# A change to a kernel

A Trainium2 kernel in raw Bass. Each change is traced through the code before it is run; then its result is given, and at the end why.

## The inputs

From the reference program:

~~~python
kernel_name = 'mk_seq_preln_d2_jaxref_r8_545c63'
~~~

The reference program's inputs, by name, type and shape:

~~~text
L0_attn_h_t: float32 [2, 1024, 128]
L0_attn_W_DQ: float32 [128, 32]
L0_attn_b_DQ: float32 [32]
L0_attn_W_UQ: float32 [32, 1024]
L0_attn_b_UQ: float32 [1024]
L0_attn_W_DKV: float32 [128, 32]
L0_attn_b_DKV: float32 [32]
L0_attn_W_UK: float32 [32, 1024]
L0_attn_b_UK: float32 [1024]
L0_attn_W_UV: float32 [32, 1024]
L0_attn_b_UV: float32 [1024]
L0_attn_W_QR: float32 [32, 256]
L0_attn_b_QR: float32 [256]
L0_attn_W_KR: float32 [128, 32]
L0_attn_b_KR: float32 [32]
L0_attn_W_O: float32 [1024, 128]
L0_attn_b_O: float32 [128]
L0_ffn_gate_w: float32 [8, 128]
L0_ffn_expert_gate: float32 [8, 352, 128]
L0_ffn_expert_up: float32 [8, 352, 128]
L0_ffn_expert_down: float32 [8, 128, 352]
L0_ffn_shared_gate: float32 [352, 128]
L0_ffn_shared_up: float32 [352, 128]
L0_ffn_shared_down: float32 [128, 352]
L1_attn_w_qkv: float32 [128, 384]
L1_attn_w_out: float32 [128, 128]
L1_ffn_Wr: float32 [128, 8]
L1_ffn_br: float32 [8]
L1_ffn_W1: float32 [8, 128, 128]
L1_ffn_b1: float32 [8, 128]
L1_ffn_W2: float32 [8, 128, 128]
L1_ffn_b2: float32 [8, 128]
~~~

## The kernel

This version passes the check below. Parts that the changes do not touch are left out, as marked.

~~~python
from contextlib import ExitStack
import numpy as np
import concourse.bass as bass
from concourse import mybir
ALU = mybir.AluOpType
ACT = mybir.ActivationFunctionType
AX_X = mybir.AxisListType.X
F32 = mybir.dt.float32
F32R = mybir.dt.float32r
BF16 = mybir.dt.bfloat16
I32 = mybir.dt.int32
P = 128
D = 128
B, S = 2, 1024
T = B * S
NT = T // P
TS = S // P
CH = 512
NCH = T // CH
TC = CH // P
# ... lines 21 to 27 left out
QH = S // CH
# ... lines 29 to 36 left out
NB = TS * TOPK + E0 - 1
QUAD = 4
NQ = -(-NB // QUAD)
QUADS = [min(QUAD, NB - QUAD * g) for g in range(NQ)]
N_ALL, Q_ALL = B * NB, B * NQ
# ... lines 42 to 44 left out
H1, DH = 16, 8
HG = 4
U1 = B * (H1 // HG)
RS = 32
# ... lines 49 to 89 left out
def maxima1(u):
    tiles = []
    for i0, c in ((0, 0), (TC, 1), (TC, 0)) if u == 0 else ((TC, 1), (TC, 0), (0, 0)):
        if c * TC == i0:
            parts = [((i0, 0, P), (i0 + 2, P, 3 * P)), ((i0 + 1, 0, 2 * P),), ((i0 + 3, 0, CH),)]
        else:
            parts = [((i, 0, CH),) for i in range(i0, i0 + TC)]
        tiles += [(r, c, p) for r in range(HG) for p in parts]
    return tiles
MX1 = [maxima1(u) for u in range(U1)]
MX1_FROM = [{(i0, c): [m[1] == c and m[2][0][0] // TC * TC == i0 for m in MX1[u]].index(True)
             for i0, c in ((TC, 1), (TC, 0), (0, 0))} for u in range(U1)]
MX1_END = [[sum(len(m[2]) for m in MX1[u][:s + 1]) for s in range(len(MX1[u]))] for u in range(U1)]
N_MX1, NMX1 = len(MX1[0]), MX1_END[0][-1]
MX1_SPLIT = [MX1_FROM[u][(0, 0) if half_of(u, 1) == 0 else (TC, 1)] for u in range(U1)]
FIRST_AHEAD = 18
SPLIT1_STEP = (MX1_SPLIT[1] + HG - 1) // HG
def first_slot(u, place):
    if u:
        return MX1_SPLIT[u] + place + 2 * HG
    steps, rest = K1_SPLIT[0] * HG, (K1 - K1_SPLIT[0]) * HG
    if place <= steps:
        return FIRST_AHEAD + (N_MX1 - FIRST_AHEAD) * place // steps
# ... lines 113 to 120 stand in the diff
SHARED_AT = {NB - 1: 2, N_ALL - 1: 3}
SECOND_FRONT = {2: (14, 3), 3: (33, 2)}
EARLY_EXPERTS, LATE_EXPERTS = (0, 3, 6, 7), (1, 2, 4, 5)
RANKS_AT, COUNTS_AT, SLOTS_AT, EXPERTS_AT, SHARES_AT = (0, 1), 2, 3, 4, (5, 6)
# ... lines 125 to 130 left out
        self.sem, self.n = sem, 0
# ... lines 132 to 135 left out
def build(nc, d, out):
    with ExitStack() as ctx:
        def sb(name, shape, dt=F32):
            return ctx.enter_context(nc.sbuf_tensor(name, shape, dt))
        def sem(name):
            return ctx.enter_context(nc.semaphore(name))
        ps = ctx.enter_context(nc.psum_tensor("ps", [P, 8, CH], F32))
# ... lines 143 to 149 stand in the diff
        xn = sb("xn", [P, NT, D])
        xs, ys = ([nc.dram_tensor(f"{n}{b}", (NQ * QUAD * P, D), F32, kind="Internal").ap() for b in range(B)]
                  for n in ("to_experts", "of_experts"))
        xnT = sb("xnT", [P, T])
# ... lines 154 to 169 left out
        v1 = early[:, 0:TS * B * H1 * (DH + 1)].rearrange("p (t b h w) -> p t b h w", t=TS, b=B, h=H1)
# ... lines 171 to 177 left out
        half = sb("half", [P, T])
# ... lines 179 to 184 left out
        key_stack1 = [stacks[:, i * HG * S:(i + 1) * HG * S].rearrange("p (r n) -> p r n", r=HG) for i in range(2)]
        query_stack1 = [cq[:, i * S:(i + 1) * S] for i in range(2)]
        first_stack = sb("first_stack", [P, HG + 1, CH], F32R)
# ... lines 188 to 200 left out
        big = sb("big", [P, 2, TS, B, D])
# ... lines 202 to 219 left out
        cos, sin = (wm[:, 0, 4 * D + i * TS * DH:4 * D + (i + 1) * TS * DH].rearrange("p (t w) -> p t w", t=TS) for i in range(2))
# ... lines 221 to 232 left out
        zero = sb("zero", [P, 1])
        gelu_first = sb("gelu_first", [1, 1])
# ... lines 235 to 250 left out
        x_in = [sem(f"x_in{i}") for i in range(NCH)]
        w0_in, wm_in, w1_in, exp1_in, out_done = map(sem, ("w0_in", "wm_in", "w1_in", "exp1_in", "out_done"))
        proj_in, zmap_in, vo_in = map(sem, ("proj_in", "zmap_in", "vo_in"))
# ... lines 254 to 259 left out
        cq_mm, cq_hi, cq_lo, kv_mm, kv_done, ckv_mm, ckv_done = map(
            sem, ("cq_mm", "cq_hi", "cq_lo", "kv_mm", "kv_done", "ckv_mm", "ckv_done"))
        cq_copied, ctx_T, rden_ok, pair_add, den_mm, bias_add = map(sem, ("rden_ok", "cq_copied", "ctx_T", "pair_add", "den_mm", "bias_add"))
        v_copied, ctx1_T, ctx1_turn = map(sem, ("v_copied", "ctx1_T", "ctx1_turn"))
        v_ones = sem("v_ones")
        z_mm, z_hi, z_lo, mx_neg_ok, mx_ok, mx1_ok = map(sem, ("z_mm", "z_hi", "z_lo", "mx_neg_ok", "mx_ok", "mx1_ok"))
        s_mm, max_done, m_split, m_turn, m_rows = map(sem, ("s_mm", "max_done", "m_split", "m_turn", "m_rows"))
        st_mm, exp_done, pv_mm, ctx_out = map(sem, ("st_mm", "exp_done", "pv_mm", "ctx_out"))
        o_mm, o_add = map(sem, ("o_mm", "o_add"))
        gate_mm, gate_step, gate_exp, gate_sub = map(sem, ("gate_mm", "gate_step", "gate_exp", "gate_sub"))
        chosen_in, count_mm, slot_ok, block_ok = map(sem, ("chosen_in", "count_mm", "slot_ok", "block_ok"))
        xs_zero, scattered = sem("xs_zero"), [sem(f"scattered{b}") for b in range(B)]
        x_load, y_store = ([sem(f"{n}{i}") for i in range(2)] for n in ("x_load", "y_store"))
        x_turn, xs_hi_ok, xs_lo_ok = map(sem, ("x_turn", "xs_hi_ok", "xs_lo_ok"))
        bg_mm, bu_mm, bsilu, bh_done, bh_turn, bh_T, by_mm, by_ok = map(
            sem, ("bg_mm", "bu_mm", "bsilu", "bh_done", "bh_turn", "bh_T", "by_mm", "by_ok"))
# ... lines 276 to 285 stand in the diff
        stage_fixed = sem("stage_fixed")
        s1_mm, max1_done, m1_split, m1_turn, m1_rows = map(
            sem, ("s1_mm", "max1_done", "m1_split", "m1_turn", "m1_rows"))
        st1_mm, masked1, exp1_done, pv1_mm, ctx1_out = map(sem, ("st1_mm", "masked1", "exp1_done", "pv1_mm", "ctx1_out"))
        o1_turn, o1_T, o1_mm, o1_add = map(sem, ("o1_turn", "o1_T", "o1_mm", "o1_add"))
        rt_mm, rt_step, idx_ok, chosen_ok, b2_ok = map(sem, ("rt_mm", "rt_step", "idx_ok", "chosen_ok", "b2_ok"))
        f_mm, gelu_done, y_mm, y_add = map(sem, ("f_mm", "gelu_done", "y_mm", "y_add"))
# ... lines 293 to 295 left out
        def max_bank(u, n):
            return MAX0_BANKS_FIRST[n % 3] if u == 0 else MAX0_BANKS[((u - 1) * NMX0 + n) % 3]
# ... lines 298 to 303 left out
        def half_rows(u, c):
            r0 = HP * DC * ((c + u) % 2)
            return slice(r0, r0 + HP * DC)
        def ctx_rows(pp, i):
            h, c = i // QH, i % QH
# ... lines 309 to 318 stand in the diff
            if u == 0 and i0 < TC:
                return first_stack[:, HG, i0 * P:(i0 + n) * P]
            return query_stack1[u % 2][:, i0 * P:(i0 + n) * P]
# ... lines 322 to 333 left out
        def _(sp):
# ... lines 335 to 350 left out
            for b in range(B):
                rows = xs[b].rearrange("(p r) n -> p (r n)", p=P)
                for c0 in range(0, NQ * QUAD * D, TS * P):
                    w = min(TS * P, NQ * QUAD * D - c0)
                    sp.dma_start(rows[:, c0:c0 + w], nothing[:, 0:w]).then_inc(xs_zero, 16)
            def load(q):
# ... lines 357 to 361 left out
                rows = xs[b][g * QUAD * P:(g + 1) * QUAD * P, :].rearrange("(p k) n -> p (k n)", p=P)[:, 0:QUADS[g] * D]
                sp.dma_start(blocks[:, q % 2].rearrange("p k n -> p (k n)")[:, 0:QUADS[g] * D], rows).then_inc(x_load[q % 2], 16)
            def store(q):
                b, g = q // NQ, q % NQ
                sp.wait_ge(by_ok, b * NB + g * QUAD + QUADS[g])
                rows = ys[b][g * QUAD * P:(g + 1) * QUAD * P, :].rearrange("(p k) n -> p (k n)", p=P)
                sp.dma_start(rows, pt[:, 6 + q % 2, 0:QUAD * D]).then_inc(y_store[q % 2], 16)
# ... lines 369 to 380 left out
            sp.wait_ge(ed_mm, NCH)
            sp.wait_ge(by_mm, N_ALL)
# ... lines 383 to 388 left out
            sp.wait_ge(out_done, 16 * NCH)
        @block.gpsimd
        def _(pool):
# ... lines 392 to 401 left out
            def copy_cq(pp, b, hf):
                cols = slice(hf * CH, (hf + 1) * CH)
                src = cq[0:3 * DC, b * S + hf * CH:b * S + (hf + 1) * CH]
                nc.gpsimd.tensor_copy(query_stack[pp][0:3 * DC, :, cols],
                                      src.unsqueeze(1).broadcast_to([3 * DC, HP, CH])).then_inc(cq_copied, 1)
# ... lines 407 to 431 left out
            def contexts_out(u):
                pool.wait_ge(rden_ok, 4 * (u + 1))
                pool.wait_ge(ctx_T, u + 1)
                for c in range(QH):
# ... lines 436 to 439 left out
                    rows = half_rows(u, c)
# ... lines 441 to 473 left out
            def gather(c, ts=range(TC)):
                b = c // QH
                if c % QH == 0:
                    for i in range(2):
                        pool.wait_ge(y_store[i], 16 * (b + 1) * NQ // 2)
                if c == 1:
                    pool.wait_ge(scattered[1], 16 * TOPK * TS)
                if c == 2:
                    pool.wait_ge(mix_add, TC * TOPK)
                if c == 3:
                    pool.wait_ge(eu_mm, 3 * NCH)
                for t in ts:
                    for k in range(TOPK):
                        i = c % QH * TC + t
                        nc.gpsimd.indirect_dma_start(
                            gathered[c][:, t, k, :], None, ys[b],
                            bass.IndirectOffsetOnAxis(ap=slot_i[:, b, k, i:i + 1], axis=0),
                            ).then_inc(gathered_in[c], 16)
            pool.wait_ge(xs_zero, 16 * B * (-(-NQ * QUAD * D // (TS * P))))
            scatter(0)
            nc.gpsimd.memset(first_stack[:, 0:HG, :].bitcast(F32), 0.0).then_inc(first_zero, 1)
# ... lines 495 to 497 left out
            nc.gpsimd.memset(v1[:, :, :, :, DH:DH + 1], 1.0).then_inc(v_ones, 1)
# ... lines 499 to 501 left out
            def stage_keys(u, pp):
                if u >= 2:
                    pool.wait_ge(stack_turn, u * 4 - 5)
# ... lines 505 to 509 left out
            def stage(u, n, dst, src, cols, ts=slice(0, TS), done=None):
                done = (u + 1) * 8 + 4 * n if done is None else done
                val = src.rearrange("p t b n -> p t (b n)")[:, ts, u * HG * DH:(u + 1) * HG * DH]
                raw = rawqk[:, n, ts].rearrange("p t (h w) -> p t h w", w=DH)
                pool.wait_ge(staged, done)
                nc.gpsimd.tensor_copy(rawqk[:, n, ts], val).then_inc(staged, 1)
                hi_a, hi_b, lo = (dst[:, ts, :, c:c + DH] for c in cols)
                pool.wait_ge(staged, done + 1)
# ... lines 518 to 522 left out
                pool.wait_ge(staged, done + 2)
                nc.gpsimd.tensor_tensor(lo, raw, hi_a.bitcast(F32), ALU.subtract).then_inc(staged, 1)
# ... lines 525 to 530 left out
            def stage_values(u, pp):
                if u >= 2:
                    pool.wait_ge(pv1_mm, u * K1 - K1)
                nc.gpsimd.tensor_copy(v_cur[pp].rearrange("p t h w -> p t (h w)"),
                                      v1.rearrange("p t b h w -> p t (b h w)")
                                      [:, :, u * HG * (DH + 1):(u + 1) * HG * (DH + 1)]).then_inc(v_copied, 1)
# ... lines 537 to 543 left out
            def second_xn(c):
                pool.wait_ge(norm_step, (c + 1) * N_NORM)
                pool.wait_ge(norm_turn, c)
                for t in range(TC):
# ... lines 548 to 563 stand in the diff
                nc.gpsimd.tensor_tensor(ta, qk, over_heads(cos, 0, DH), ALU.mult).then_inc(pool_rope_mul, 1)
                nc.gpsimd.tensor_tensor(tb[:, :, :, 0:h], qk[:, :, :, h:DH], over_heads(sin, 0, h), ALU.mult).then_inc(pool_rope_mul, 1)
                nc.gpsimd.tensor_tensor(tb[:, :, :, h:DH], qk[:, :, :, 0:h], over_heads(sin, h, DH), ALU.mult).then_inc(pool_rope_mul, 1)
                pool.wait_ge(pool_rope_mul, 3 * (done + 1))
                nc.gpsimd.tensor_tensor(qk, ta, tb, ALU.add).then_inc(pool_rope, 1)
                pool.wait_ge(pool_rope, done + 1)
            pool.wait_ge(consts, N_CONST)
            pool.wait_ge(xs_zero, 16 * B * (-(-NQ * QUAD * D // (TS * P))))
            nc.gpsimd.memset(kstage[0][:, :, :, 3 * DH:3 * DH + 2].bitcast(F32), 1.0).then_inc(stage_fixed, 1)
            pool.wait_ge(stage_fixed, 1)
            for n in range(2):
                pool_ropes(0, n)
# ... lines 576 to 589 stand in the diff
            pool.wait_ge(stage_fixed, 4)
            stage_keys(1, 1)
# ... lines 592 to 602 stand in the diff
                    gather(3, [k - 3])
                if k == 5:
                    second_xn(2)
            stage_queries(2, 0)
            for k in range(7, K1):
                mask(0, k)
            for u in range(1, U1):
                if u + 2 < U1 and u != U1 // B - 2:
                    stage_keys(u + 2, u % 2)
                for k in range(K1_SPLIT[u]):
                    mask(u, k)
                    if u == U1 // B - 2 and k == 0:
                        pool_ropes(3, 0)
                if u == U1 // B - 2:
                    stage_keys(u + 2, u % 2)
                    pool_ropes(3, 1)
# ... lines 619 to 629 left out
        def _(act):
            def copy(dst, src):
                return nc.scalar.activation(dst, src, ACT.Copy)
# ... lines 633 to 647 left out
            def ln_evacuate(k, c, bank):
                n = LAST_NORM_ORDER.index(c) if k == 2 else c
                act.wait_ge(ln_turn, k * NCH + n + 1)
                copy(xnT[:, c * CH:(c + 1) * CH], bank).then_inc(ln_xT, 1)
            def first_xnT(c):
                act.wait_ge(ln_turn, c + 1)
                copy(xnT[:, c * CH:(c + 1) * CH], ps[:, XNT_BANKS[c], :]).then_inc(ln_xT, 1)
# ... lines 655 to 666 left out
            def z_hi_copy(u, pp, k):
                h, c = k % HP, k // HP
                act.wait_ge(z_mm, u * 4 + (k + 1))
                copy(key_stack[pp][0:NZ, h, c * CH:(c + 1) * CH], ps[0:NZ, z_bank(u, k), :]).then_inc(z_hi, 1)
            def exp0(u, pp, k, i):
# ... lines 672 to 677 left out
                nc.scalar.activation(pt0(k, i), ps[:, ST0_BANKS[i % 2], :], ACT.Exp, scale=SCALE0).then_inc(exp_done, 1)
            def context_T(u):
                act.wait_ge(pv_mm, (u + 1) * TS)
                if u:
                    act.wait_ge(ctx_out, QH * u)
                copy(cT[:, 1, :], ps[:, CTX_BANK, :]).then_inc(ctx_T, 1)
# ... lines 684 to 691 left out
            def max_rows(u, k):
                h, hf = k // 2, k % 2
                act.wait_ge(m_turn, u * 4 + k + 1)
                copy(query_stack[u % 2][96:NZM, h, hf * CH:(hf + 1) * CH], ps[96:NZM, turn_bank(u, k), :]).then_inc(m_rows, 1)
# ... lines 696 to 761 left out
            copy(vo[:], ps[:, VO_BANK, :].rearrange("p (c g n) -> p c g n", c=QH, g=2)).then_inc(prep_done, 1)
            act.wait_ge(prep_mm, 4)
            copy(vo_bias[:], ps[:, VO_BIAS_BANK, 0:D]).then_inc(prep_done, 1)
# ... lines 765 to 769 left out
            def hi_weights(e):
# ... lines 771 to 773 left out
                copy(w_hi[:, e, :], wm[:, e, 0:2 * F0]).then_inc(w_hi_ok, 1)
            def shared_silu(c, fs=range(3)):
                for f in fs:
# ... lines 777 to 780 left out
                    if n >= 2:
                        act.wait_ge(h_done, n - 1)
                    nc.scalar.activation(silu_pt(n)[0:m], ps[0:m, gate_bank(n), :], ACT.Silu).then_inc(silu_done, 1)
# ... lines 784 to 791 left out
            def front_turned(c):
                act.wait_ge(norm_turn, c + 1)
                copy(front_xT[c], ps[:, FRONT_BANKS[c], :]).then_inc(norm_xT, 1)
            def front_qkv(c, t):
                i, b, bank = c % 2 * TC + t, c // 2, ps[:, FRONT_BANKS[c], :]
                act.wait_ge(qkv_mm, c * TC + (t + 1))
                copy(v1[:, i, b, :, 0:DH], bank[:, 2 * D:3 * D].rearrange("p (h w) -> p h w", w=DH)).then_inc(v_out, 1)
                copy(big[:, :, i, b, :], bank[:, 0:2 * D].rearrange("p (k n) -> p k n", k=2)).then_inc(qk_out, 1)
            def stack_queries(u, pp, n):
                act.wait_ge(stack_turn, u * 4 + (2 * n + 2))
                copy(queries1(u, half_of(u, n) * TC, TC), ps[:, TURN1_BANK, :]).then_inc(stacked, 1)
            def stack_keys(u, pp, n, r):
                act.wait_ge(stack_turn, u * 4 + (2 * n + 1))
                rows = slice(RS * r, RS * (r + 1))
                copy(key_piece(u, r, half_of(u, n))[rows], ps[rows, TURN1_BANK, :]).then_inc(stacked, 1)
            def block_x_hi(q):
                act.wait_ge(x_turn, q + 1)
                w = QUADS[q % NQ] * P
                copy(xs_hi[q % 2][:, 0:w], ps[:, XT_BANK, 0:w]).then_inc(xs_hi_ok, 1)
# ... lines 811 to 815 left out
            def block_h_T(n):
                act.wait_ge(bh_turn, n + 1)
                copy(pt[:, 4 + n % 2, 0:3 * P], ps[:, 4 + n % 2, 0:3 * P]).then_inc(bh_T, 1)
            def block_y(n):
# ... lines 820 to 823 left out
                copy(pt[:, 6 + q % 2, k * D:(k + 1) * D], ps[:, 4 + n % 2, 3 * P:4 * P]).then_inc(by_ok, 1)
# ... lines 825 to 827 left out
            for i in range(N_ALL):
                c = SHARED_AT.get(i)
# ... lines 830 to 840 left out
                if c == 2:
                    block_y(i)
                    shared_silu(2, [1])
# ... lines 844 to 859 stand in the diff
                act.wait_ge(m1_turn, u * 2 + (n + 1))
                copy(queries1(u, half_of(u, n) * TC, TC), ps[:, TURN1_BANK, :]).then_inc(m1_rows, 1)
            def exps1(u, t, g, first):
# ... lines 863 to 866 left out
                nc.scalar.activation(pt[:, 4 * (t % 2) + 2 * g:4 * (t % 2) + 2 * g + 2, 0:w],
                                     ps[:, ST1_BANKS[2 * g]:ST1_BANKS[2 * g] + 2, 0:w], ACT.Exp,
                                     scale=SCALE1).then_inc(exp1_done, 1)
            def context1_T(u, n):
# ... lines 871 to 873 left out
                copy(cT[:, n, :], ps[:, CTX_BANK, :]).then_inc(ctx1_T, 1)
# ... lines 875 to 901 left out
            def unit1(u, pp, s=True, t=True):
                for k in range(K1):
                    for g in range(2):
# ... lines 905 to 911 left out
                        elif k in STACK1_KEYS:
                            du, n, r = STACK1_KEYS[k]
                            if u + du < U1:
                                stack_keys(u + du, (u + du) % 2, n, r + g)
                        if k == 2 and g == 0 and s:
                            stack_queries(u + 1, 1 - pp, 1)
                        if k == 7 and g == 0 and t:
                            stack_queries(u + 2, pp, 0)
# ... lines 920 to 925 left out
                        if (u, k, g) in SECOND_QKV:
                            front_qkv(*SECOND_QKV[u, k, g])
                    if k == 0:
                        context1_T(u - 1, 1)
# ... lines 930 to 943 stand in the diff
            max_rows1(0, 0, 0)
            first_unit1()
            for u in range(1, U1):
                unit1(u, u % 2, s=(u + 1 < U1), t=(u + 2 < U1))
            context1_T(U1 - 1, 1)
            for c in range(NCH):
# ... lines 950 to 952 left out
                copy(pt[:, c % 2, :], ps_wide[:, c % 2, :]).then_inc(o1_T, 1)
# ... lines 954 to 957 left out
            nc.scalar.activation(gelu_first[:], zero[0:1, :], ACT.Gelu)
            act.wait_ge(idx_ok, 1)
            for c in range(NCH):
                if c % (NCH // B) == 0:
                    b = c // (NCH // B)
                    for k in range(2):
                        e = act.value_load(idx_i[0:1, b, k:k + 1], min_val=0, max_val=E1 - 1)
                        copy(chosen[:, b, k, :], experts1[:, bass.ds(e, 1), :].rearrange("p o n -> p (o n)")).then_inc(chosen_ok, 1)
                        copy(b2[:, b, k, :], b2_all[:, bass.ds(e, 1), :].rearrange("p o n -> p (o n)")).then_inc(chosen_ok, 1)
# ... lines 967 to 976 left out
        def _(pe):
            mm = nc.tensor.matmul
            def ln_turns(k, c):
                n = LAST_NORM_ORDER.index(c) if k == 2 else c
                pe.wait_ge(ln_xn, k * NT + (n + 1) * TC)
                if k or n >= 2:
                    pe.wait_ge(ln_xT, k * NCH + n - 1 if n >= 2 else k * NCH)
# ... lines 984 to 1017 left out
            def value_bias():
# ... lines 1019 to 1021 left out
                mm(o, ones[0:1, :], bo[:], start=False, stop=True).then_inc(prep_mm, 1)
# ... lines 1023 to 1031 left out
            def scores_max(u, n):
# ... lines 1033 to 1035 left out
                if c == 0 and (u == 0 and h == 0 or u == UH) and j % TC == 0:
                    pe.wait_ge(cq_lo, QH * b + j // TC + 1)
# ... lines 1038 to 1178 left out
            for n in range(NMX0):
# ... lines 1180 to 1203 left out
                if n == 20:
                    pe.wait_ge(kv_done, NCH)
# ... lines 1206 to 1213 left out
            pe.wait_ge(cq_lo, NCH)
# ... lines 1215 to 1234 left out
            def shared_up(c, fs=range(3)):
                for f in fs:
                    n, m = 3 * c + f, FM[f]
                    if n >= 2:
                        pe.wait_ge(h_done, n - 1)
# ... lines 1240 to 1243 left out
                    for bank, w0, done in ((gate_bank(n), 0, eg_mm), (up_bank(n), F0, eu_mm)):
                        mm(ps[0:m, bank, :], wm[:, E0, w0 + f * P:w0 + f * P + m], xnT[:, c * CH:(c + 1) * CH],
                           start=True, stop=True).then_inc(done, 1)
            def shared_down(c, ts=range(TC)):
                pe.wait_ge(h_done, 3 * c + 3)
                if c < 2:
                    pe.wait_ge(o_add, 3 + c)
# ... lines 1251 to 1257 stand in the diff
                        ins = mm(ps[:, DOWN_BANKS[c], t * P:(t + 1) * P], hidden_pt(3 * c + f)[0:m, t * P:(t + 1) * P],
                                 wm[0:m, E0, 2 * F0 + f * D:2 * F0 + (f + 1) * D], start=(f == 0), stop=(f == 2))
                if TC - 1 in ts:
                    ins.then_inc(ed_mm, 1)
# ... lines 1262 to 1265 left out
            for c in range(2, NCH):
                o_mms(c)
            shared_up(1)
            shared_down(0)
            second_turns(2)
            second_turns(3)
            shared_down(1)
            gate_logits(1, 0)
            gate_logits(1, 1)
            def front_turn(c):
# ... lines 1276 to 1278 left out
                if c == 1:
                    pe.wait_ge(qk_out, c * TC)
# ... lines 1281 to 1283 left out
            def front_qkv(c, t):
                if t == 0:
                    pe.wait_ge(norm_xT, c + 1)
                else:
                    pe.wait_ge(qk_out, c * TC + t)
                mm(ps[:, FRONT_BANKS[c], 0:3 * D], front_xT[c][:, t * P:(t + 1) * P], wqkv,
                   start=True, stop=True).then_inc(qkv_mm, 1)
            def block_x_turns(q):
                pe.wait_ge(x_load[q % 2], 16 * (q // 2 + 1))
                if q:
                    pe.wait_ge(xs_lo_ok, q)
# ... lines 1295 to 1297 left out
            def turn_stack(u, pp, n, before):
                hf, src = half_of(u, n // 2), (kstage, qstage)[n % 2][pp]
                if u == 0:
                    pe.wait_ge(staged, 4 * (n + 1))
                elif n < 2:
                    pe.wait_ge(staged, (u + 1) * 8 + 4 * (n + 1))
                pe.wait_ge(*before)
                for t in range(TC):
                    ins = nc.tensor.transpose(ps[:, TURN1_BANK, t * P:(t + 1) * P].bitcast(F32R),
                                              src[:, hf * TC + t].rearrange("p h w -> p (h w)"), identr[:])
                ins.then_inc(stack_turn, 1)
            expert_of = {}
            def block_up(n):
                q, k = QUAD_OF[n], PLACE[n]
                e = expert_of[n] = pe.value_load(block_i[0:1, n // NB, n % NB:n % NB + 1], min_val=0, max_val=E0 - 1)
                pe.wait_ge(xs_lo_ok, q + 1)
                if n >= 2:
                    pe.wait_ge(bh_done, n - 1)
                hi, lo = xs_hi[q % 2][:, k * P:(k + 1) * P], xs_lo[q % 2][:, k * P:(k + 1) * P]
                for bank, w0, done in ((n % 2, 0, bg_mm), (2 + n % 2, F0, bu_mm)):
                    o = ps[:, bank, 0:F0]
                    whi, wlo = (w[:, bass.ds(e, 1), w0:w0 + F0].rearrange("p o n -> p (o n)") for w in (w_hi, w_lo))
                    mm(o, hi, wlo, start=True, stop=False)
                    mm(o, hi, whi, start=False, stop=False)
                    mm(o, lo, whi, start=False, stop=True).then_inc(done, 1)
            def block_h_turns(n):
                pe.wait_ge(bh_done, n + 1)
                if n >= 2:
                    pe.wait_ge(by_ok, n - 1)
# ... lines 1327 to 1330 left out
            def block_down(n):
                pe.wait_ge(bh_T, n + 1)
                for f in range(3):
                    m = FM[f]
                    wd = wm[0:m, bass.ds(expert_of[n], 1), 2 * F0 + f * D:2 * F0 + (f + 1) * D].rearrange("p o n -> p (o n)")
# ... lines 1336 to 1341 stand in the diff
            block_up(0)
            for i in range(N_ALL):
                c = SHARED_AT.get(i)
# ... lines 1345 to 1357 left out
                if c == 2:
                    block_down(i)
                    shared_up(2, [1])
                    block_x_turns(NQ)
                    shared_up(2, [2])
# ... lines 1363 to 1370 stand in the diff
                    if i == FRONT_TURN[c]:
                        if c == 0:
                            pe.wait_ge(w1_in, 16 * W1_LOADS)
                        front_turn(c)
# ... lines 1375 to 1406 stand in the diff
                for t in range(TC):
                    ins = nc.tensor.transpose(ps[:, TURN1_BANK, t * P:(t + 1) * P].bitcast(F32R),
                                              qstage[pp][:, half_of(u, n) * TC + t].rearrange("p h w -> p (h w)"), identr[:])
                ins.then_inc(m1_turn, 1)
            def scores1(u, pp, r, t, first):
                c, parts = ST1[u][t]
# ... lines 1413 to 1416 left out
                for j, o, w in parts:
                    keys = key_piece(u, r, j // TC)
                    ins = mm(ps[:, ST1_BANKS[r], o:o + w], keys[:, j % TC * P:(j % TC + 1) * P],
                             queries1(u, (c + 1) * TC - w // P, w // P), start=(o == 0), stop=(o == parts[-1][1]))
                if r % 2:
                    ins.then_inc(st1_mm, 1)
            def values1(u, pp, t):
                c, parts = ST1[u][t]
# ... lines 1425 to 1445 left out
            def second_front_at(u, k, end):
                if (u, k, end) in SECOND_TURN:
                    pe.wait_ge(stacked, (u + 2) * NSTACK1 + HG)
                    front_turn(SECOND_TURN[u, k, end])
                if (u, k, end) in SECOND_QKV:
                    c, t = SECOND_QKV[u, k, end]
                    if u and (k, end) == (7, 1):
                        pe.wait_ge(stacked, (u + 2) * NSTACK1 + (HG + 1))
                    if (k, end) == (9, 1):
                        pe.wait_ge(m1_rows, u * 2 + 3)
                    if (k, end) == (1, 1):
                        pe.wait_ge(stacked, (u + 1) * NSTACK1 + (2 * HG + 1))
# ... lines 1458 to 1491 left out
            def unit1(u, pp, s=True, t=True):
                for k in range(K1):
                    for r in range(HG):
# ... lines 1495 to 1506 left out
                        if k == 7 and t:
                            turn_stack(u + 2, pp, 1, (qk_out, TS + TC + 1) if u == 1 else (stacked, (u + 2) * NSTACK1 + HG))
# ... lines 1509 to 1515 left out
                    if k == 0 and u == 1:
                        turn_stack(2, 0, 2, (stacked, 2 * NSTACK1 + (HG + 1)))
                    if k == 2:
                        turn_context1(u - 1, 1, (stacked, (u + 2) * NSTACK1) if s else (m1_rows, u * 2 + 1))
                    if k == 3 and t:
                        turn_stack(u + 2, pp, 0, (m1_rows, u * 2 + 2))
                    if k == K1 - 2:
                        turn_context1(u, 0, (qk_out, TS + TC + 3) if u == 1 else
# ... lines 1524 to 1543 stand in the diff
                scores_max1(0, 0, n)
            first_unit1()
            for u in range(1, U1):
                unit1(u, u % 2, s=(u + 1 < U1), t=(u + 2 < U1))
# ... lines 1548 to 1571 left out
            pe.wait_ge(o1_add, NCH)
            for c in LAST_NORM_ORDER[0:3]:
                ln_turns(2, c)
            pe.wait_ge(ln_xT, 2 * NCH + 2)
# ... lines 1576 to 1581 left out
            pe.wait_ge(ln_xT, 3 * NCH - 1)
            def f_mms(c):
                if c == LAST_NORM_ORDER[3]:
                    pe.wait_ge(ln_xT, 3 * NCH)
# ... lines 1586 to 1609 left out
        def _(dve):
# ... lines 1611 to 1691 left out
            def first_cq_lo(c):
                cols, bank = slice(c * CH, (c + 1) * CH), CQ_BANKS[c]
# ... lines 1694 to 1697 left out
            def z_lo_part(u, pp, k):
# ... lines 1699 to 1701 left out
                rows = slice(2 * DC, 3 * DC + 1)
# ... lines 1703 to 1738 left out
            def last_context(u):
# ... lines 1740 to 1743 left out
                for c in range(QH):
                    rows = half_rows(u, c)
# ... lines 1746 to 1956 left out
            def shared_hidden(c, f):
                n, m = 3 * c + f, FM[f]
                dve.wait_ge(silu_done, n + 1)
                dve.wait_ge(eu_mm, n + 1)
                v.tensor_tensor(hidden_pt(n)[0:m], ps[0:m, up_bank(n), :], silu_pt(n)[0:m], ALU.mult).then_inc(h_done, 1)
            def shared_add(c):
                dve.wait_ge(ed_mm, c + 1)
                xc = x[:, c * TC:(c + 1) * TC, :].rearrange("p t n -> p (t n)")
                v.tensor_tensor(xc, ps[:, DOWN_BANKS[c], :], xc, ALU.add).then_inc(moe_add, 1)
# ... lines 1966 to 1996 left out
            def mix(c, k, t):
                if k == 0 and t == 0:
                    dve.wait_ge(gathered_in[c], 16 * TC * TOPK)
                    dve.wait_ge(moe_add, NCH if c >= 2 else B)
# ... lines 2001 to 2046 left out
            def second_front(c, n):
                if n < TOPK * TC:
                    mix(c, n // TC, n % TC)
                elif n < TOPK * TC + N_NORM:
                    norm_op(c, n - TOPK * TC)
            def front_xn(c):
                dve.wait_ge(norm_step, c * N_NORM + N_NORM)
                if c == 0:
                    dve.wait_ge(scattered[0], 16 * TOPK * TS)
                else:
                    dve.wait_ge(norm_turn, c)
# ... lines 2058 to 2077 stand in the diff
                v.tensor_tensor(xs_lo[q % 2][:, 0:w], ps[:, XT_BANK, 0:w], xs_hi[q % 2][:, 0:w].bitcast(F32),
                                ALU.subtract).then_inc(xs_lo_ok, 1)
            def block_hidden(n):
                dve.wait_ge(bsilu, n + 1)
                dve.wait_ge(bu_mm, n + 1)
# ... lines 2083 to 2087 left out
            for i in range(N_ALL):
# ... lines 2089 to 2092 left out
                if i == NB - 1:
                    shared_hidden(2, 0)
# ... lines 2095 to 2100 left out
                if i == N_ALL - 1:
                    shared_hidden(3, 0)
                    shared_hidden(3, 1)
                if i in RANKS_AT:
                    ranks(1, RANKS_AT.index(i))
# ... lines 2106 to 2109 left out
                if i in SHARES_AT:
                    shares(SHARES_AT.index(i))
                for c in range(NCH // B):
                    if i == 20 and c == 0:
                        dve.wait_ge(w1_in, 16 * W1_LOADS)
                    if i in FRONT_MIX[c]:
                        front_mix(c, FRONT_MIX[c].index(i))
                    if i == FRONT_STATS[c]:
                        front_stats(c)
                    if i in FRONT_RSTD[c]:
# ... lines 2120 to 2128 stand in the diff
                for i, o, w in parts:
                    n = TS * r + (i if i < TC else 2 * (i - TC) + c)
                    dst = (mx if i < TC else mx_part)[pp][:, n:n + 1]
                    tile = ps[:, max1_bank(u, s), o:o + w]
                    if c == i // TC:
                        v.tensor_tensor_reduce(tile, tile, later[:, CH - w:CH], 1.0, NEG, ALU.add, ALU.max,
                                               dst).then_inc(max1_done, 1)
                    else:
                        v.tensor_reduce(dst, tile, AX_X, ALU.max).then_inc(max1_done, 1)
            def split_max1(u, pp, n):
                dve.wait_ge(max1_done, u * NMX1 + (NMX1 if n else MX1_END[u][MX1_SPLIT[u] - 1]))
# ... lines 2140 to 2146 left out
                hi, lo = (qstage[pp][:, t0:t0 + TC, :, 3 * DH + i] for i in range(2))
                v.tensor_scalar(hi, m, -1.0, None, ALU.mult).then_inc(m1_split, 1)
# ... lines 2149 to 2151 left out
            def contexts_out1(u, n):
# ... lines 2153 to 2156 left out
                v.reciprocal(r, a[:, :, :, DH]).then_inc(ctx1_out, 1)
# ... lines 2158 to 2168 left out
            def unit1(u, pp, s):
                for k in range(K1):
                    for r in range(HG):
                        for n in range(first_slot(u, HG * k + r), first_slot(u, HG * k + r + 1)):
                            if n < N_MX1:
                                maximum1(u, pp, n)
                            elif s:
# ... lines 2176 to 2181 left out
                    if k == 2 and u:
                        contexts_out1(u - 1, 1)
                    if k == K1 - 2:
# ... lines 2185 to 2191 stand in the diff
                maximum1(0, 0, n)
            for u in range(U1):
                unit1(u, u % 2, s=(u + 1 < U1))
# ... lines 2195 to 2238 left out
def lay_out(i):
# ... lines 2240 to 2257 left out
    cos = np.concatenate([c, c], 1).reshape(TS, P, DH).transpose(1, 0, 2)
    sin = np.concatenate([-s, s], 1).reshape(TS, P, DH).transpose(1, 0, 2)
# ... lines 2260 to 2297 left out
~~~

## The check

Each version is built for the chip and then run in the instruction-level simulator with its race detector on. The run must end, and the outputs must be finite and agree with the reference within bounds. A version can fail by a data race, a semaphore race, a deadlock, NaN or inf, wrong values, a read of memory that it has not written, or a refusal by the build. The simulator fills memory that was never written with NaN and refuses most reads of bytes that still belong to an earlier tile. The race detector takes semaphore waits and drains, with what follows from them, as order. Queue order serves between TensorE's matmuls and transposes, except in the row-tile case below; on another engine it does not order a compute instruction's write after an earlier compute instruction's read, whatever the distance. It also counts as data races, when nothing orders them, two engines on one PSUM bank and 32-partition quadrant, reads included; two matmuls from different row tiles of one tiling mode into one bank and quadrant; and two Pool instructions in which different Q7 cores both read or both write the same 16 partitions, the cores being counted from each operand's start partition. A wait on an engine's compute instruction covers its earlier compute instructions. Most reads of SBUF or PSUM bytes last written under another tensor's name are refused, padding included.

## Change 1, to the kernel above

~~~diff
--- before.py
+++ after.py
@@ -113,8 +113,10 @@
     return N_MX1 + -(-(place - steps) * (N_MX1 - HG) // rest)
 NSTACK1 = 2 * (HG + 1)
 STACK1_KEYS = {0: (1, 1, 0), 1: (1, 1, 2), 4: (2, 0, 0), 5: (2, 0, 2)}
-FRONT_MIX, FRONT_STATS, FRONT_RSTD, FRONT_XN = ((28, 29), (34, 35)), (30, 36), ((31, 32), (37, 38)), (33, 39)
-FRONT_TURN, FRONT_QKV, FRONT_ROPE, FRONT_STACK = (33, 39), (34, 40), (44, 45), (44, 45)
+FRONT_MIX, FRONT_STATS, FRONT_RSTD, FRONT_XN = ((28, 29), (33, 34)), (30, 35), ((31, 32), (36, 37)), (33, 38)
+FRONT_TURN, FRONT_QKV = (33, 39), (34, 40)
+FIRST_KEYS, FIRST_QUERIES, FIRST_MAX = 41, 43, 44
+FIRST_KEY_COPIES = {41: (0, 1), 42: (2, 3)}
 SECOND_TURN = {(0, 6, 1): 2, (1, 6, 0): 3}
 SECOND_QKV = {(0, 7, 1): (2, 0), (0, 8, 0): (2, 1), (0, 9, 1): (2, 2), (1, 1, 1): (2, 3),
               (1, 6, 1): (3, 0), (1, 7, 1): (3, 1), (1, 8, 0): (3, 2), (1, 9, 1): (3, 3)}
@@ -143,7 +145,7 @@
         ps_wide, ps_pair, ps_ctx, ps_misc = ps[:, 0:4, :], ps[:, 4:6, :], ps[:, 6, :], ps[:, 7, :]
         MAX0_BANKS, TURN0_BANK, DEN_BANK, ST0_BANKS, CTX_BANK = (0, 1, 7), 2, 3, (4, 5), 6
         MAX1_BANKS, ST1_BANKS, TURN1_BANK = (0, 1), (2, 3, 4, 5), 7
-        MAX0_BANKS_FIRST, MAX1_BANKS_FIRST = (4, 5, 7), (6, 5)
+        MAX0_BANKS_FIRST, MAX1_BANKS_FIRST = (4, 5, 7), (6, 4, 5)
         PREP_BANKS, VO_BANK, VO_BIAS_BANK, CKV_BANK, Z0_BANKS_FIRST = (0, 1), 6, 3, 1, (2, 3)
         XNT_BANKS, CQ_BANKS, KV_BANKS, TURN0_BANKS_FIRST = (4, 5, 0, 0), (6, 0, 6, 6), (7, 1, 2, 3), (4, 5, 2, 3)
         x = sb("x", [P, NT, D])
@@ -276,10 +278,10 @@
         gathered_in, mix_add = [sem(f"gathered{c}") for c in range(NCH)], sem("mix_add")
         eg_mm, eu_mm, silu_done, h_done, ed_mm, moe_add = map(
             sem, ("eg_mm", "eu_mm", "silu_done", "h_done", "ed_mm", "moe_add"))
-        first_zero = sem("first_zero")
+        first_zero, half_zero = sem("first_zero"), sem("half_zero")
         w_early_ok, w_hi_ok, w_lo_ok = map(sem, ("w_early_ok", "w_hi_ok", "w_lo_ok"))
         norm_step, norm_xn, norm_turn, norm_xT = map(sem, ("norm_step", "norm_xn", "norm_turn", "norm_xT"))
-        qkv_mm, qk_out, v_out, rope_mul, rope_step = map(sem, ("qkv_mm", "qk_out", "v_out", "rope_mul", "rope_step"))
+        qkv_mm, qk_out, v_out = map(sem, ("qkv_mm", "qk_out", "v_out"))
         pool_rope_mul, pool_rope = map(sem, ("pool_rope_mul", "pool_rope"))
         staged, stack_turn, stacked = map(sem, ("staged", "stack_turn", "stacked"))
         keys_zero = [sem(f"keys_zero{i}") for i in range(2)]
@@ -309,10 +311,10 @@
             g = HP * ((c + pp) % 2) + h
             return slice(DC * g, DC * (g + 1))
         XT_BANK, ROUTE_BANKS, XNT1_BANKS, OUT_BANKS = 7, (7, 6), (0, 1, 6, 7), (2, 2, 4, 5)
-        DOWN_BANKS = (4, 5, 6, 4)
+        DOWN_BANKS = (4, 5, 6, 3)
         FRONT_BANKS = (6, 6, TURN1_BANK, TURN1_BANK)
         def max1_bank(u, s):
-            return (MAX1_BANKS if u or s >= MX1_SPLIT[0] else MAX1_BANKS_FIRST)[s % 2]
+            return MAX1_BANKS[s % 2] if u or s >= MX1_SPLIT[0] else MAX1_BANKS_FIRST[s % 3]
         def key_piece(u, r, c):
             return first_stack[:, r, :] if u == c == 0 else key_stack1[u % 2][:, r, c * CH:(c + 1) * CH]
         def queries1(u, i0, n=1):
@@ -548,16 +550,16 @@
                     nc.gpsimd.tensor_scalar(xn[:, t, :], x[:, c * TC + t, :], mv[:, c % 2 * TC + t, 0:1],
                                             norm[:, c % 2, 3, t:t + 1], ALU.subtract, ALU.mult).then_inc(norm_xn, 1)
             def pool_ropes(c, n):
-                a, done = 1 - n, 2 * (c - 1 if c else 0) + n
+                a, done = 1 - n, 2 * c + n
                 i0, b, h = c % 2 * TC, c // 2, DH // 2
                 qk = big[:, a, i0:i0 + TC, b, :].rearrange("p t (h w) -> p t h w", w=DH)
-                space = xnT[:, c % 2 * S:(c % 2 + 1) * S] if c else half[:, 2 * a * CH:2 * (a + 1) * CH]
+                space = xnT[:, c % 2 * S:(c % 2 + 1) * S] if c >= QH else half[:, 2 * a * CH:2 * (a + 1) * CH]
                 scratch = space.rearrange("p (k t h w) -> p k t h w", k=2, t=TC, w=DH)
                 ta, tb = scratch[:, 0], scratch[:, 1]
                 def over_heads(tab, lo, hi):
                     return tab[:, i0:i0 + TC, lo:hi].unsqueeze(2).broadcast_to([P, TC, H1, hi - lo])
                 pool.wait_ge(qk_out, c * TC + TC)
-                if c:
+                if c >= QH:
                     pool.wait_ge(mix_add, (c + 1) * TC * TOPK)
                 else:
                     pool.wait_ge(w1_in, 16 * W1_LOADS)
@@ -576,14 +578,13 @@
                 first_stage(0, n)
             pool.wait_ge(x_turn, Q_ALL)
             nc.gpsimd.memset(kstage[1][:].bitcast(F32), 0.0).then_inc(stage_fixed, 1)
-            pool.wait_ge(bu_mm, N_ALL)
-            nc.gpsimd.memset(key_stack1[0][:, :, CH:S].bitcast(F32), 0.0).then_inc(keys_zero[0], 1)
             for n in range(2):
-                pool.wait_ge(rope_step, n + 1)
+                pool_ropes(1, n)
                 first_stage(1, n)
             pool.wait_ge(v_out, TS)
             pool.wait_ge(v_ones, 1)
             stage_values(0, 0)
+            pool.wait_ge(bu_mm, N_ALL)
             nc.gpsimd.memset(qstage[1][:].bitcast(F32), 0.0).then_inc(stage_fixed, 1)
             pool.wait_ge(stage_fixed, 3)
             nc.gpsimd.memset(kstage[1][:, :, :, 3 * DH:3 * DH + 2].bitcast(F32), 1.0).then_inc(stage_fixed, 1)
@@ -592,11 +593,10 @@
             stage_queries(1, 1)
             stage_values(1, 1)
             nc.gpsimd.memset(key_stack1[0][:, :, 0:CH].bitcast(F32), 0.0).then_inc(keys_zero[0], 1)
-            gather(2, [0, 1])
             for k in range(7):
                 mask(0, k)
-                if k in (0, 1):
-                    gather(2, [2 + k])
+                if k < 3:
+                    gather(2, [(0,), (1,), (2, 3)][k])
                 if k == 3:
                     stage_keys(2, 0)
                 if k >= 3:
@@ -844,16 +844,11 @@
                     block_x_hi(NQ)
                     shared_silu(2, [2])
                     block_silu(NB)
-                if i in FRONT_STACK:
-                    for r in range(2):
-                        if i == FRONT_STACK[0] and r == 0:
-                            act.wait_ge(first_zero, 1)
-                        stack_keys(0, 0, 0, 2 * FRONT_STACK.index(i) + r)
                 for c in range(NCH // B):
                     if i == FRONT_TURN[c]:
                         front_turned(c)
                     for t in range(TC):
-                        if i == FRONT_QKV[c] + t:
+                        if c == 0 and i == FRONT_QKV[c] + t:
                             front_qkv(c, t)
             block_y(N_ALL - 1)
             def max_rows1(u, pp, n):
@@ -930,14 +925,15 @@
                     if k == K1_SPLIT[u]:
                         context1_T(u, 0)
             shared_silu(3, [2])
-            stack_queries(0, 0, 0)
             act.wait_ge(bu_mm, N_ALL)
             act.wait_ge(consts, N_CONST)
-            copy(key_stack1[1].rearrange("p r n -> p (r n)"), zero[:].broadcast_to([P, HG * S])).then_inc(keys_zero[1], 1)
-            act.wait_ge(keys_zero[0], 1)
+            copy(key_stack1[0][:, :, CH:S], zero[:].unsqueeze(2).broadcast_to([P, HG, CH])).then_inc(half_zero, 1)
+            nc.scalar.activation(gelu_first[:], zero[0:1, :], ACT.Exp)
+            act.wait_ge(half_zero, 1)
             for r in range(HG):
                 stack_keys(0, 0, 1, r)
             stack_queries(0, 0, 1)
+            copy(key_stack1[1].rearrange("p r n -> p (r n)"), zero[:].broadcast_to([P, HG * S])).then_inc(keys_zero[1], 1)
             act.wait_ge(keys_zero[1], 1)
             for i in range(2):
                 act.wait_ge(y_store[i], 16 * B * NQ // 2)
@@ -1251,7 +1247,7 @@
                 elif c == 2:
                     pe.wait_ge(slot_ok, B)
                 else:
-                    pe.wait_ge(by_ok, N_ALL - 1)
+                    pe.wait_ge(h_done, 3 * c + 2)
                 for t in ts:
                     for f in range(3):
                         m = FM[f]
@@ -1336,6 +1332,34 @@
                     ins = mm(ps[:, 4 + n % 2, 3 * P:4 * P], pt[0:m, 4 + n % 2, f * P:(f + 1) * P], wd,
                              start=(f == 0), stop=(f == 2))
                 ins.then_inc(by_mm, 1)
+            def scores_max1(u, pp, s):
+                r, c, parts = MX1[u][s]
+                if s == 0:
+                    pe.wait_ge(stacked, u * NSTACK1 + (HG + 1))
+                if u == 0 and s == MX1_SPLIT[0]:
+                    pe.wait_ge(stacked, NSTACK1)
+                    pe.wait_ge(silu_done, 3 * NCH)
+                if u and c == 0 and s == MX1_FROM[u][TC, 0] + TC * r:
+                    pe.wait_ge(stacked, u * NSTACK1 + (HG + 1 + r + 1))
+                if u and s == MX1_SPLIT[u]:
+                    pe.wait_ge(stacked, (u + 1) * NSTACK1)
+                if u == 0 and s == 0:
+                    pe.wait_ge(qk_out, TS)
+                if u == 0 and s in (1, 2):
+                    pe.wait_ge(by_ok, N_ALL - 2 + s)
+                if u == 0 and s < MX1_SPLIT[0]:
+                    if s >= 3:
+                        pe.wait_ge(max1_done, MX1_END[0][s - 3])
+                elif s >= 2:
+                    pe.wait_ge(max1_done, u * NMX1 + MX1_END[u][s - 2])
+                elif u:
+                    pe.wait_ge(max1_done, (u - 1) * NMX1 + MX1_END[u - 1][s - 2])
+                bank = ps[:, max1_bank(u, s), :]
+                keys = key_piece(u, r, c)
+                for i, o, w in parts:
+                    ins = mm(bank[:, o:o + w], queries1(u, i), keys[:, 0:w],
+                             start=(o == 0), stop=(o == parts[-1][1]))
+                ins.then_inc(s1_mm, 1)
             block_x_turns(0)
             pe.wait_ge(w_lo_ok, E0)
             pe.wait_ge(block_ok, 1)
@@ -1363,8 +1387,6 @@
                     shared_down(2)
                     pe.wait_ge(block_ok, B)
                     block_up(NB)
-                if i == FRONT_STACK[0]:
-                    turn_stack(0, 0, 0, (xs_lo_ok, Q_ALL))
                 if i == COUNTS_AT:
                     expert_counts(1)
                 for c in range(NCH // B):
@@ -1375,32 +1397,13 @@
                     for t in range(TC):
                         if i == FRONT_QKV[c] + t:
                             front_qkv(c, t)
+                if i == FIRST_KEYS:
+                    turn_stack(0, 0, 0, (xs_lo_ok, Q_ALL))
+                if i == FIRST_QUERIES:
+                    turn_stack(0, 0, 1, (stacked, HG))
+                if i == N_ALL - 1:
+                    scores_max1(0, 0, 0)
             block_down(N_ALL - 1)
-            def scores_max1(u, pp, s):
-                r, c, parts = MX1[u][s]
-                if s == 0:
-                    pe.wait_ge(stacked, u * NSTACK1 + (HG + 1))
-                if u == 0 and s == MX1_SPLIT[0]:
-                    pe.wait_ge(stacked, NSTACK1)
-                    pe.wait_ge(silu_done, 3 * NCH)
-                if u and c == 0 and s == MX1_FROM[u][TC, 0] + TC * r:
-                    pe.wait_ge(stacked, u * NSTACK1 + (HG + 1 + r + 1))
-                if u and s == MX1_SPLIT[u]:
-                    pe.wait_ge(stacked, (u + 1) * NSTACK1)
-                if u == 0 and s == 0:
-                    pe.wait_ge(qk_out, TS)
-                if u == 0 and s == 1:
-                    pe.wait_ge(by_ok, N_ALL)
-                if s >= 2:
-                    pe.wait_ge(max1_done, u * NMX1 + MX1_END[u][s - 2])
-                elif u:
-                    pe.wait_ge(max1_done, (u - 1) * NMX1 + MX1_END[u - 1][s - 2])
-                bank = ps[:, max1_bank(u, s), :]
-                keys = key_piece(u, r, c)
-                for i, o, w in parts:
-                    ins = mm(bank[:, o:o + w], queries1(u, i), keys[:, 0:w],
-                             start=(o == 0), stop=(o == parts[-1][1]))
-                ins.then_inc(s1_mm, 1)
             def turn_max1(u, pp, n, before):
                 pe.wait_ge(m1_split, u * 4 + (2 * n + 2))
                 pe.wait_ge(*before)
@@ -1524,20 +1527,16 @@
                                       (stacked, (u + 2) * NSTACK1 + (HG + 1)) if t else (m1_rows, u * 2 + 2))
                     second_front_at(u, k, 1)
             shared_up(3, [2])
-            turn_stack(0, 0, 1, (stacked, HG))
-            shared_down(3, [0])
-            for n in range(2):
+            for n in range(1, 4):
                 scores_max1(0, 0, n)
-            shared_down(3, [1])
             turn_stack(0, 0, 2, (stacked, HG + 1))
-            for n in range(2, 4):
+            for n in range(4, 8):
                 scores_max1(0, 0, n)
-            shared_down(3, [2])
-            for n in range(4, 6):
+                shared_down(3, [n - 4])
+            for n in range(8, MX1_SPLIT[0]):
                 scores_max1(0, 0, n)
             turn_stack(0, 0, 3, (stacked, 2 * HG + 1))
-            shared_down(3, [3])
-            for n in range(6, MX1_SPLIT[0] + 2):
+            for n in range(MX1_SPLIT[0], MX1_SPLIT[0] + 2):
                 scores_max1(0, 0, n)
             turn_max1(0, 0, 0, (stacked, NSTACK1))
             for n in range(MX1_SPLIT[0] + 2, first_slot(0, 0)):
@@ -2058,20 +2057,18 @@
                 for t in range(TC):
                     v.tensor_scalar(xn[:, t, :], x[:, c * TC + t, :], mv[:, c * TC + t, 0:1], norm[:, c, 3, t:t + 1],
                                     ALU.subtract, ALU.mult).then_inc(norm_xn, 1)
-            def front_rope(n):
-                a, h = 1 - n, DH // 2
-                qk = big[:, a, TC:TS, 0, :].rearrange("p t (h w) -> p t h w", w=DH)
-                scratch = half[:, 2 * a * CH:2 * (a + 1) * CH].rearrange("p (k t h w) -> p k t h w", k=2, t=TC, w=DH)
-                ta, tb = scratch[:, 0], scratch[:, 1]
-                def over_heads(tab, lo, hi):
-                    return tab[:, TC:TS, lo:hi].unsqueeze(2).broadcast_to([P, TC, H1, hi - lo])
-                dve.wait_ge(qk_out, TS)
-                dve.wait_ge(pool_rope, 2)
-                v.tensor_tensor(ta, qk, over_heads(cos, 0, DH), ALU.mult).then_inc(rope_mul, 1)
-                v.tensor_tensor(tb[:, :, :, 0:h], qk[:, :, :, h:DH], over_heads(sin, 0, h), ALU.mult).then_inc(rope_mul, 1)
-                v.tensor_tensor(tb[:, :, :, h:DH], qk[:, :, :, 0:h], over_heads(sin, h, DH), ALU.mult).then_inc(rope_mul, 1)
-                dve.wait_ge(rope_mul, 3 * (n + 1))
-                v.tensor_tensor(qk, ta, tb, ALU.add).then_inc(rope_step, 1)
+            def front_qkv(t):
+                bank = ps[:, FRONT_BANKS[1], :]
+                dve.wait_ge(qkv_mm, TC + t + 1)
+                v.tensor_copy(v1[:, TC + t, 0, :, 0:DH], bank[:, 2 * D:3 * D].rearrange("p (h w) -> p h w", w=DH)).then_inc(v_out, 1)
+                v.tensor_copy(big[:, :, TC + t, 0, :], bank[:, 0:2 * D].rearrange("p (k n) -> p k n", k=2)).then_inc(qk_out, 1)
+            def first_keys(r):
+                dve.wait_ge(stack_turn, 1)
+                rows = slice(RS * r, RS * (r + 1))
+                v.tensor_copy(first_stack[rows, r, :], ps[rows, TURN1_BANK, :]).then_inc(stacked, 1)
+            def first_queries():
+                dve.wait_ge(stack_turn, 2)
+                v.tensor_copy(first_stack[:, HG, :], ps[:, TURN1_BANK, :]).then_inc(stacked, 1)
             def block_x_lo(q):
                 dve.wait_ge(xs_hi_ok, q + 1)
                 w = QUADS[q % NQ] * P
@@ -2120,9 +2117,15 @@
                         front_rstd(c, FRONT_RSTD[c].index(i))
                     if i == FRONT_XN[c]:
                         front_xn(c)
-                if i in FRONT_ROPE:
-                    front_rope(FRONT_ROPE.index(i))
-            shared_hidden(3, 2)
+                    for t in range(TC):
+                        if c == 1 and i == FRONT_QKV[c] + t:
+                            front_qkv(t)
+                if i == FIRST_KEYS:
+                    dve.wait_ge(first_zero, 1)
+                for r in FIRST_KEY_COPIES.get(i, ()):
+                    first_keys(r)
+                if i == FIRST_QUERIES:
+                    first_queries()
             def maximum1(u, pp, s):
                 r, c, parts = MX1[u][s]
                 dve.wait_ge(s1_mm, u * N_MX1 + (s + 1))
@@ -2185,7 +2188,9 @@
                         contexts_out1(u, 0)
             for n in range(MX1_SPLIT[0]):
                 maximum1(0, 0, n)
-                if n == 6:
+                if n == 0:
+                    shared_hidden(3, 2)
+                if n == 9:
                     shared_add(3)
             split_max1(0, 0, 0)
             for n in range(MX1_SPLIT[0], first_slot(0, 0)):
~~~

### Trace

1. Hunks in order.
- Front constants move (`FRONT_MIX`, `FRONT_XN` and others); `FIRST_KEYS=41`, `FIRST_QUERIES=43`, `FIRST_KEY_COPIES` are new.
- `MAX1_BANKS_FIRST` becomes banks 6, 4, 5, taken `s % 3`. `DOWN_BANKS[3]` goes from 4 to 3.
- Semaphore `half_zero` is added; `rope_mul` and `rope_step` go.
- Pool: `pool_ropes` is renumbered `2*c+n` and also does chunk 1; the `key_stack1[0]` right-half memset goes; the `bu_mm` wait moves down; `gather(2)` is respread.
- ACT: the first keys and queries and chunk 1's qkv copies leave; it zeroes the right half and runs a small Exp.
- PE: `scores_max1` moves up, its tile 0 runs at block 45, and two `turn_stack` calls enter the block loop.
- DVE: `front_rope` goes; `front_qkv`, `first_keys` and `first_queries` arrive; `shared_hidden(3,2)` moves behind maximum 0.

2. Counts. NB = 8·2+8−1 = 23, so N_ALL = 46 and the last i is 45. NSTACK1 = 10. MX1[0] starts with the (0,0) tiles: 3 parts for each of 4 rows, 12 tiles; `MX1_SPLIT[0]` is 12 if `half_of(0,1)` is 1, as the zeroed right half implies.

3. Do two engines on `qk_out` make a race? ACT gives 1 to 4 and DVE 5 to 8. PE's `front_turn(1)` has `pe.wait_ge(qk_out, c * TC)`, that is 4, before chunk 1's matmuls, and DVE waits for those with `qkv_mm >= TC+t+1`. ACT's increment 9 follows chunk 2's matmul, which follows `pe.wait_ge(qk_out, TS)` on PE. `v_out` precedes `qk_out` on each queue and is covered by the same waits.

4. `stacked`: DVE gives 1 to 4 (keys) and 5 (queries). ACT's sixth waits `stack_turn` 3, and PE issues that turn only after `(stacked, HG + 1)`, that is 5. ACT then reaches 10 with four keys and one query, matching NSTACK1.

5. Does the loop hang at 40 to 43? PE's `front_qkv(1,1)` waits `qk_out` 5, which DVE supplies at i=40 from PE's matmul at i=40. At 41 PE turns the keys and DVE copies r=0,1, then r=2,3 at 42; at 43 PE needs `stacked` 4 and DVE then awaits `stack_turn` 2. No later PE instruction is needed. The staged counts 4 and 8 come from Pool's first two stages, ahead of `pool.wait_ge(x_turn, Q_ALL)`.

6. `turn_stack(0,0,0,(xs_lo_ok,Q_ALL))` now stands at 41 instead of 44. Q_ALL is 12, and quad 11 holds blocks 43 to 45. If PE turned quad 11 only at iteration 42, this would hang. That call lies in left-out lines; xs_hi's two slots let it run any time from about block 39, so the printed lines show no cycle. This remains an open risk.

7. First maxima banks. Tile 0 writes bank 6: chunk 1's readers end at `qk_out` 8, waited. Tile 1 writes bank 4 after `by_ok` 45, so block 44 (bank 4) is copied out. Tile 2 writes bank 5 after `by_ok` 46, so block 45 is out. From tile 3, `MX1_END[0][s - 3]` matches the three-bank period. At tile 12 banks 0 and 1 are taken after `silu_done` 12. Tiles 0 to 2 now precede the `h_done` 12 wait, so `up_bank(11)` must not be 4, 5 or 6; its definition is left out, and the `silu_done` wait indicates the gate side uses 0 or 1.

8. Down bank 3. `shared_down` first waits `h_done` 12, so the new wait for 11 is redundant. That covers DVE's earlier read of bank 3 for block 45 and any read of `up_bank(11)`. Is DVE's `shared_add(3)` ordered before `scores1` writes bank 3? It follows maximum 9 and precedes `split_max1(0,0,0)`; `turn_max1` waits `m1_split` 2 before `first_unit1`. That wait covers the add, and also the reads of banks 4, 5 and 6.

9. Order of DVE and PE there: tile 0 is issued before `block_down(45)`, maximum 0 runs, then `shared_hidden(3,2)` needs `shared_up(3,[2])`, already issued. The downs go with tiles 4 to 7, and `shared_add(3)` after maximum 9 finds `ed_mm` 4. PE's tile 11 needs only maximum 8. Nothing circles.

10. Pool ropes: `done` is 0,1 / 2,3 / 4,5 / 6,7 and `pool_rope_mul` gains 3 each. Chunk 1 reuses `half`, but the preceding `pool.wait_ge(pool_rope, done + 1)` ends chunk 0's reads. The in-place `qk` add follows the three multiplies' wait. No second engine ropes into `half` now.

11. `keys_zero[0]` drops from two increments to one. ACT's own wait on it is gone. Unit 2's left-half keys are ordered without it: the memset precedes `stage_keys(2, 0)` on Pool, whose `staged` PE awaits before turning. A hidden wait for 2 would hang, but none is printed.

12. Right-half zero: ACT's copy follows `bu_mm` N_ALL, then `act.wait_ge(half_zero, 1)` precedes `stack_keys(0, 0, 1, r)`. `zero` is [P,1], unsqueezed to [P,1,1] and broadcast to [P,HG,CH]: legal. DVE's key copies wait `first_zero`, as ACT did; PSUM reads and 32-row starts are legal on VectorE. The second `gelu_first` write comes after many cross-engine waits.

13. Pool's `first_stage(1)` and `stage_values(0,0)` now precede `bu_mm`; the layout of `v_cur` is left out. The wait still stands before `qstage[1]` and the left-half memset. `gather(2)` ends after mask 2, while mixing starts at slot 14 (k=3), so no cycle is seen.

14. Nothing printed fails. The riskiest new access is the write to bank 3, closed by `h_done` 12 before and `m1_split` after. What remains are the unseen place of quad 11's turn, `up_bank(11)` and the layout of `v_cur`. The forecast is a pass.

Verdict before the run: it passes the check (chance of passing: 77 in 100).

### Result

The version passed the check.

## Why change 1 passed

A near version failed with a semaphore race:

~~~text
SemaphoreRace: Pool (I-772) increments semaphore 215:keys_zero0 from 1 to 2 and is not ordered after Activation (I-2481)'s wait for it >= 1, which can be met by Activation (I-2478) (incremented it to 1) and also by this update: on hardware the wait may pass after either.
~~~

From that version to this one:

~~~diff
--- before.py
+++ after.py
@@ -279,5 +279,5 @@
         eg_mm, eu_mm, silu_done, h_done, ed_mm, moe_add = map(
             sem, ("eg_mm", "eu_mm", "silu_done", "h_done", "ed_mm", "moe_add"))
-        first_zero = sem("first_zero")
+        first_zero, half_zero = sem("first_zero"), sem("half_zero")
         w_early_ok, w_hi_ok, w_lo_ok = map(sem, ("w_early_ok", "w_hi_ok", "w_lo_ok"))
         norm_step, norm_xn, norm_turn, norm_xT = map(sem, ("norm_step", "norm_xn", "norm_turn", "norm_xT"))
@@ -928,7 +928,7 @@
             act.wait_ge(bu_mm, N_ALL)
             act.wait_ge(consts, N_CONST)
-            copy(key_stack1[0][:, :, CH:S], zero[:].unsqueeze(2).broadcast_to([P, HG, CH])).then_inc(keys_zero[0], 1)
+            copy(key_stack1[0][:, :, CH:S], zero[:].unsqueeze(2).broadcast_to([P, HG, CH])).then_inc(half_zero, 1)
             nc.scalar.activation(gelu_first[:], zero[0:1, :], ACT.Exp)
-            act.wait_ge(keys_zero[0], 1)
+            act.wait_ge(half_zero, 1)
             for r in range(HG):
                 stack_keys(0, 0, 1, r)
~~~

The easy place to break is the zeroing of `key_stack1[0]`, which two engines now share. ACT zeroes the right half, and Pool still zeroes the left half with `.then_inc(keys_zero[0], 1)`. The code has ACT wait for its own copy before `stack_keys(0, 0, 1, r)` writes into that half.

In the near version ACT's copy also incremented `keys_zero[0]`, and ACT then waited for it to reach 1. The message names the pair: Activation (I-2478) raised the semaphore to 1, Pool (I-772) raised it from 1 to 2, and Pool's increment is not ordered after the wait of Activation (I-2481). Nor is it ordered after ACT's increment, so it could meet the wait while ACT's copy was still unfinished. Pool's instruction is likely the left-half memset, the only Pool increment of `keys_zero[0]` printed.

This version gives ACT's copy `.then_inc(half_zero, 1)` and follows it with `act.wait_ge(half_zero, 1)`. Only that copy is printed as incrementing `half_zero`, so passing the wait means the right half is zero. Pool's memset keeps `keys_zero[0]`.

The deciding rule is behind the message: a wait must not be satisfiable by a further increment that is ordered neither after the wait nor after the increments that the wait counts. The version before the change was not exposed there: both increments of `keys_zero[0]` were Pool's.

On a chip. No chip run of this version is shown, and a pass in the simulator leaves that open.

The trace in hindsight. The forecast was right. Steps 11 and 12 touch the deciding place: one increment left on `keys_zero[0]`, and the wait on `half_zero` before the key copies. Neither asks whether another increment could meet that wait, so the near version's fault is not named.

Step 1 is false in "two `turn_stack` calls enter the block loop": `turn_stack(0, 0, 0, (xs_lo_ok, Q_ALL))` already stood in that loop, at `FRONT_STACK[0]`, so only the queries' turn enters it. Step 7 is true but too narrow in "Tiles 0 to 2 now precede the `h_done` 12 wait": PE issues tiles 0 to 4 before it, since the first `shared_down(3, [n - 4])` follows tile 4. Tile 4 also waits for maximum 1, which DVE issues after `shared_hidden(3,2)`; tiles 0 to 3 have no such cover.

Steps 6, 7 and 13 leaned on left-out lines (quad 11's turn, `up_bank`, `v_cur`), and step 13's mixing slot is a guess. The pass settles those doubts for the simulator only.

To carry over. When part of a buffer's initialisation moves to another engine, check that the semaphore its wait reads is not also incremented, without order, by the engine that keeps the other part.
